# A change to a kernel

A Trainium2 kernel in raw Bass. Each change is traced through the code before it is run; then its result is given, and at the end why.

## The inputs

From the reference program:

~~~python
kernel_name = 'mk_adaln_d1_jaxref_r8_5d3679'
~~~

The reference program's inputs, by name, type and shape:

~~~text
L0_attn_x: float32 [4, 1024, 256]
L0_attn_ln1_w: float32 [256]
L0_attn_in_proj_w: float32 [4256, 256]
L0_attn_conv_w: float32 [2176, 1, 4]
L0_attn_conv_b: float32 [2176]
L0_attn_A_log: float32 [32]
L0_attn_D_param: float32 [32]
L0_attn_dt_bias: float32 [32]
L0_attn_mnorm_w: float32 [2048]
L0_attn_out_proj_w: float32 [256, 2048]
L0_attn_ln2_w: float32 [256]
L0_attn_mlp_in_w: float32 [2048, 256]
L0_attn_mlp_out_w: float32 [256, 1024]
L0_ffn_weight: float32 [256, 256]
L0_ffn_rram_variation: float32 [256, 256]
L0_c: float32 [4, 256]
L0_wmod: float32 [256, 1536]
~~~

## The kernel

This version passes the check below. Parts that the changes do not touch are left out, as marked.

~~~python
from contextlib import ExitStack
import concourse.bass as bass
from concourse import mybir
F32 = mybir.dt.float32
F32R = mybir.dt.float32r
BF16 = mybir.dt.bfloat16
ALU = mybir.AluOpType
ACT = mybir.ActivationFunctionType
P = 128
HID = 256
KH = HID // P
BATCH, SEQ = 4, 1024
HEADS, HD, NS = 32, 64, 64
DIN = HEADS * HD
TAPS = 4
INTER = 1024
EPS = 1e-5
T = 512
CH = 128
NC = T // CH
IPB = SEQ // T
NI = BATCH * IPB
YT = DIN // P
TPS = 2
HPS = 2 * TPS
SPI = YT // TPS
SPB = SPI * IPB
NSTEP = SPB * BATCH
WT = 2 + 2 * YT
MOD = 6 * HID
THX, SCX, THW, SCW = 0.33, 0.5, 0.2, 0.6
def wait(eng, sem, value):
    if isinstance(value, int) and value <= 0:
        return
    eng.wait_ge(sem, value)
def wait_apart(eng, sem, value):
    if not isinstance(value, int):
        value = eng.to_reg(value)
        eng.wait_ge(sem, 1)
    eng.wait_ge(sem, value)
def mamba_phase(nc, x, w_in, ln1, conv_w, conv_b, a_log, d_par, dt_bias, w_out, mnorm, c_t, w_mod,
                h_dram, o_dram, mod_dram):
    ctx = ExitStack()
    with ctx:
        def sb(name, shape, dt=F32):
            return ctx.enter_context(nc.sbuf_tensor(name, shape, dt))
        def sem(name):
            return ctx.enter_context(nc.semaphore(name))
        inject = sb("inject", [P, NC, CH])
        ident = inject[:, 0, :]
# ... lines 51 to 55 left out
        w_o = sb("w_o", [P, YT, HID])
# ... lines 57 to 82 left out
        a_t = hs[:, :, 1 * HEADS:2 * HEADS]
# ... lines 84 to 101 left out
        yb = sb("yb", [P, YT, T])
        sq = sb("sq", [P, T])
        acc = sb("acc", [P, T])
        o_acc = sb("o_acc", [P, NC, HID])
# ... lines 106 to 111 left out
        pj = [ctx.enter_context(nc.psum_tensor(f"pj{i}", [P, T], F32)) for i in range(2)]
        da = [ctx.enter_context(nc.psum_tensor(f"da{i}", [P, T], F32)) for i in range(2)]
        yp = [ctx.enter_context(nc.psum_tensor(f"yp{i}", [P, T], F32)) for i in range(2)]
        ma = ctx.enter_context(nc.psum_tensor("ma", [P, T], F32))
        mb = ctx.enter_context(nc.psum_tensor("mb", [P, T], F32))
# ... lines 117 to 127 left out
        w_loaded = [sem(f"w_loaded{n}") for n in range(4)]
        def tile_count(i, idx):
            return WT * i + idx + 1
        class At:
            def __init__(self, b, j):
                self.k = SPB * b + j if not isinstance(b, int) or b else j
                self.js = j % SPB
                self.i = IPB * b + j // SPI if not isinstance(b, int) or b else j // SPI
                self.q = (j // SPI) % IPB
                self.st = j % SPI
                self.b = b
        block = ctx.enter_context(nc.Block())
        HEAD = 5
        TAIL = SPB + HEAD
        def run(eng, slot):
            for j in range(HEAD):
                slot(0, j)
            with eng.Fori(0, BATCH - 1) as b:
                for j in range(HEAD, HEAD + SPB):
                    slot(b, j)
            for j in range(HEAD, TAIL):
                slot(BATCH - 1, j)
        def exists(b, j, back):
            if isinstance(b, int):
                return 0 <= SPB * b + j - back < NSTEP
            return True
        def out_slot(b, j):
            at = At(b, j)
            if at.st == 6 and exists(b, j, 0):
                return True, 0, at.i
            if at.st == 2 and exists(b, j, SPI) :
                return True, 1, at.i - 1
            return None
        def blk_count(b, j):
            base = (2 * SPB + 2 * SPI) * b if not isinstance(b, int) or b else 0
            full = j // SPB
            js = j % SPB
            return base + (2 * SPB + 2 * SPI) * full + 2 * (js + 1) + 2 * max(0, js + 1 - SPI)
        @block.sync
        def _(sp):
            sp.sem_inc(s["o_stored"], 16)
            sp.dma_start(cs_t[:, :, :], c_t).then_inc(s["small_loaded"], 16)
            sp.dma_start(wm.rearrange("p (k n) -> p k n", k=KH), w_mod.rearrange("(k p) n -> p k n", p=P)
# ... lines 171 to 175 left out
            for n in range(WT // 2):
# ... lines 177 to 187 left out
                if n == 0:
                    for dst, src in ((cw[:, :, :], conv_w),
# ... lines 190 to 192 left out
                                     (mn_c[:, :], mnorm)):
                        sp.dma_start(dst, src).then_inc(s["small_loaded"], 16)
            sp.dma_start(w_o[:, :, :], w_out.rearrange("(t p) n -> p t n", p=P)).then_inc(s["wo_loaded"], 16)
            def store_h(i):
                sp.wait_ge(s["h_done"], 2 * i + 2)
                sp.dma_start(h_dram[bass.ds(i * T, T), :].rearrange("(c p) n -> p c n", p=P), xt[:, :, :]
                             ).then_inc(s["h_stored"], 16)
            store_h(0)
            def slot(b, j):
# ... lines 202 to 216 left out
                if at.st == 4 and exists(b, j, 5):
                    if not isinstance(b, int) or b or j >= SPI:
                        sp.wait_ge(s["o_scaled"], 4 * at.i)
                        sp.dma_start(o_dram[bass.ds((at.i - 1) * T, T), :].rearrange("(c p) n -> p c n", p=P),
                                     o_acc[:, :, :]).then_inc(s["o_stored"], 16)
            run(sp, slot)
            sp.wait_ge(s["o_stored"], 16 * (NI + 1))
            sp.wait_ge(s["h_stored"], 16 * NI)
        @block.gpsimd
        def _(pool):
# ... lines 227 to 233 left out
            pool.affine_select(out=inject[:, :, :], in_=inject[:, :, :], compare_op=ALU.not_equal, fill=1.0, base=0,
                               pattern=[[0, NC], [-1, CH]], channel_multiplier=1).then_inc(s["consts"], 1)
            for r in range(3):
                third = select[32 * r:32 * r + 32, :, :]
                pool.wait_ge(s["consts"], 5 + r)
                pool.affine_select(out=third, in_=third, compare_op=ALU.not_equal, fill=1.0, base=0,
                                   pattern=[[-1, HEADS], [0, P // 2]], channel_multiplier=1).then_inc(s["consts"], 1)
            pool.wait_ge(s["consts"], 8)
            def norm_power(i):
                pool.wait_ge(s["ve_done"], i + 1)
                if not isinstance(i, int) or i:
                    pool.wait_ge(s["xn_done"], 4 * i)
                pool.tensor_tensor(rstd[:, :], ve[:, :], neg_half[:, :], ALU.pow).then_inc(s["rstd_done"], 1)
            def modulate(i, row, part):
                if part == 0:
                    pool.wait_ge(s["xn_done"], 4 * i + 4)
                    pool.wait_ge(s["row_loaded"], 16 * (row + 1))
                    pool.tensor_tensor(xt[:, :, :], xt[:, :, :], mod_row[:, 1:2, :].broadcast_to([P, NC, HID]), ALU.mult
                                       ).then_inc(s["h_done"], 1)
                else:
                    pool.wait_ge(s["h_done"], 2 * i + 1)
                    pool.tensor_tensor(xt[:, :, :], xt[:, :, :], mod_row[:, 0:1, :].broadcast_to([P, NC, HID]), ALU.add
                                       ).then_inc(s["h_done"], 1)
            def rms_power(i):
                pool.wait_ge(s["ms_done"], i + 1)
                if not isinstance(i, int) or i:
                    pool.wait_ge(s["hs_done"], 4 * i)
                pool.tensor_tensor(r1[:, :], ms[:, :], neg_half[:, :], ALU.pow).then_inc(s["r1_done"], 1)
# ... lines 262 to 265 left out
            def slot(b, j):
# ... lines 267 to 272 left out
                def decay_matrix(h):
                    d = dec[:, buf, h, :]
                    pool.tensor_tensor(d, d, g_s[:, m.q, :, :].rearrange("p c t -> p (c t)"), ALU.mult
                                       ).then_inc(s["m_done"], 1)
                def add_squares(t):
                    o = At(b, j - 3)
                    wait_apart(pool, s["sq_done"], 2 * (k - 3) + t + 1)
                    if o.st == 0 and t == 0:
                        if not isinstance(b, int) or k >= SPI:
                            wait_apart(pool, s["q_ready"], o.i)
                        pool.tensor_copy(acc[:, :], sq[:, :]).then_inc(s["acc_done"], 1)
                    else:
                        pool.wait_ge(s["acc_done"], 2 * (k - 3) + t)
                        pool.tensor_tensor(acc[:, :], acc[:, :], sq[:, :], ALU.add).then_inc(s["acc_done"], 1)
                def gate(t):
                    o = At(b, j - 2)
                    pool.wait_ge(s["skip_done"], 2 * (k - 2) + t + 1)
                    pool.wait_ge(s["pj_taken"], tile_count(o.i, 4 + 4 * o.st + t))
                    ytile = yb[:, TPS * o.st + t, :]
                    pool.tensor_tensor(ytile, ytile, xc[:, o.js % 2, t, :], ALU.mult).then_inc(s["gate_done"], 1)
                if mid:
                    pool.wait_ge(s["g_taken"], m.i + 1)
# ... lines 295 to 304 left out
                if mid:
                    pool.wait_ge(s["wend_done"], 2 * k)
                    pool.wait_ge(s["xdt_done"], 2 * k)
                    if old:
                        pool.wait_ge(s["ds_ready"], k - 1)
# ... lines 310 to 334 left out
            def squares(i):
                act.wait_ge(s["h_done"], 2 * i + 2)
                for c in range(NC):
                    act.activation(hs[:, c, :], xt[:, c, :], ACT.Square, accum_out=ssq[:, c:c + 1]
                                   ).then_inc(s["ssq_done"], 1)
            def scale_h(i):
                act.wait_ge(s["r1_done"], i + 1)
                act.wait_ge(s["ssq_done"], 4 * i + 4)
                for c in range(NC):
                    act.activation(hs[:, c, :], xt[:, c, :], ACT.Copy, scale=r1[:, c:c + 1]).then_inc(s["hs_done"], 1)
# ... lines 345 to 360 left out
            def softplus_parts(i):
                act.wait_ge(s["a_done"], i + 1)
                act.activation(e_t[:, :, :], a_t[:, :, :], ACT.Exp, scale=-1.0).then_inc(s["e_done"], 1)
                act.wait_ge(s["e_done"], i + 1)
                act.activation(l_t[:, :, :], e_t[:, :, :], ACT.Ln, bias=1.0).then_inc(s["l_done"], 1)
# ... lines 366 to 437 left out
        def _(dve):
            def token_norm_a(i):
                dve.wait_ge(s["x_loaded"], 16 * (i + 1))
                for c in range(NC):
                    dve.bn_stats(stats[:, c, :], xt[:, c, :]).then_inc(s["bn_done"], 1)
                wait_apart(dve, s["bn_done"], 8 * i + 4)
                for c in range(NC):
                    dve.bn_aggr(mv[:, c, :], stats[:, c, :]).then_inc(s["bn_done"], 1)
                dve.wait_ge(s["bn_done"], 8 * i + 8)
                dve.tensor_scalar(ve[:, :], mv[:, :, 1], EPS, None, ALU.add).then_inc(s["ve_done"], 1)
            def token_norm_b(i):
                dve.wait_ge(s["rstd_done"], i + 1)
                for c in range(NC):
                    dve.tensor_scalar(xt[:, c, :], xt[:, c, :], mv[:, c, 0:1], rstd[:, c:c + 1], ALU.subtract, ALU.mult
                                      ).then_inc(s["xn_done"], 1)
            def token_ms(i):
                dve.wait_ge(s["ssq_done"], 4 * i + 4)
                dve.tensor_scalar(ms[:, :], ssq[:, :], 1.0 / HID, EPS, ALU.mult, ALU.add).then_inc(s["ms_done"], 1)
            token_norm_a(0)
            dve.wait_ge(s["small_loaded"], 16 * 9)
            dve.wait_ge(s["mod_ready"], 3)
            for n in range(3):
                dve.tensor_copy(mod_s[:, n * T:(n + 1) * T], [ma, mb, yp[0]][n][0:BATCH, :]).then_inc(s["mod_fix"], 1)
            dve.wait_ge(s["mod_fix"], 3)
            for o in (1, 4):
                dve.tensor_scalar(mod_s[:, o * HID:(o + 1) * HID], mod_s[:, o * HID:(o + 1) * HID], 1.0, None, ALU.add
                                  ).then_inc(s["mod_fix"], 1)
            for n, o in enumerate((2, 5)):
# ... lines 466 to 469 left out
                dve.wait_ge(s["mod_sign"], 3 * n + 1)
                dve.tensor_scalar(mag, mag, 0.25, None, ALU.max).then_inc(s["mod_sign"], 1)
                dve.tensor_scalar(sgn, g, 0.0, 2.0, ALU.is_ge, ALU.mult).then_inc(s["mod_sign"], 1)
                dve.wait_ge(s["mod_sign"], 3 * n + 3)
                dve.scalar_tensor_tensor(g, sgn, -1.0, mag, ALU.add, ALU.mult).then_inc(s["mod_fix"], 1)
            for n in range(WT // 2):
                dve.wait_ge(w_loaded[n % 4], 16 * (n // 4 + 1))
# ... lines 477 to 490 left out
            for t in range(YT):
                dve.tensor_scalar(w_o[:, t, :], w_o[:, t, :], mn_c[:, t:t + 1], None, ALU.mult).then_inc(s["wo_ready"], 1)
            def conv_pair(tiles, halo, taps, halo0, tap0, q, between=None):
                if q:
                    dve.wait_ge(halo, halo0)
                for n, (ch, rows, dst) in enumerate(tiles):
                    if q == 0:
                        dve.memset(raw[0:rows, n, 0:TAPS - 1], 0.0).then_inc(halo, 1)
                    else:
                        dve.tensor_copy(raw[0:rows, n, 0:TAPS - 1], tail[0:rows, ch, :]).then_inc(halo, 1)
                for k in range(TAPS - 1):
                    if between and k == TAPS - 2:
                        between()
                    for n, (ch, rows, dst) in enumerate(tiles):
                        dve.wait_ge(halo, halo0 + n + 1) if k == 0 else dve.wait_ge(taps, tap0 + 2 * (k - 1) + n + 1)
                        dve.scalar_tensor_tensor(dst, raw[0:rows, n, k:k + T], cw[0:rows, ch, k:k + 1], dst,
                                                 ALU.mult, ALU.add).then_inc(taps, 1)
                for n, (ch, rows, dst) in enumerate(tiles):
                    dve.tensor_copy(tail[0:rows, ch, :], raw[0:rows, n, T:T + TAPS - 1]).then_inc(halo, 1)
            def split_tokens(i):
                for kk, bank in ((0, mb), (1, pj[0])):
                    dve.wait_ge(s["ht_ready"], 2 * i + kk + 1)
                    wait(dve, s["pj_ready"], WT * i)
                    dve.tensor_copy(h_hi[:, kk, :], bank[:, :]).then_inc(s["hh_done"], 1)
                    dve.wait_ge(s["hh_done"], 2 * i + kk + 1)
                    dve.tensor_tensor(h_lo[:, kk, :], bank[:, :], h_hi[:, kk, :].bitcast(F32), ALU.subtract
                                      ).then_inc(s["hl_done"], 1)
            def time_step_input(i):
                dve.wait_ge(s["dtt_ready"], i + 1)
                dve.tensor_tensor(u_t[:, :, :], mb[:, 0:NC * HEADS].rearrange("p (c h) -> p c h", c=NC),
                                  dtb[:, :].unsqueeze(1).broadcast_to([P, NC, HEADS]), ALU.add).then_inc(s["u_done"], 1)
                dve.wait_ge(s["u_done"], i + 1)
                dve.scalar_tensor_tensor(a_t[:, :, :], u_t[:, :, :], -1.0, u_t[:, :, :], ALU.mult, ALU.max).then_inc(s["a_done"], 1)
            def conv_bc(i, q):
                dve.wait_ge(s["pj_taken"], tile_count(i, 1))
                conv_pair([(YT, P, cc[:, q, :]), (YT + 1, NS, bb[:, :])], s["bc_halo"], s["bc_tap"], 4 * i, 6 * i, q)
            def time_steps(i, q):
                c0 = 8 * i
                def link(n, ins):
                    ins.then_inc(s["dtc"], 1)
                    dve.wait_ge(s["dtc"], c0 + n)
                dve.wait_ge(s["l_done"], i + 1)
                link(1, dve.tensor_scalar(m_t[:, :, :], e_t[:, :, :], 1.0, 1.0, ALU.add, ALU.is_equal))
                dve.tensor_tensor(l_t[:, :, :], l_t[:, :, :], m_t[:, :, :], ALU.add).then_inc(s["dtc"], 1)
                link(3, dve.tensor_scalar(a_t[:, :, :], e_t[:, :, :], 1.0, 1.0, ALU.add, ALU.subtract))
                link(4, dve.tensor_tensor(a_t[:, :, :], a_t[:, :, :], m_t[:, :, :], ALU.add))
# ... lines 537 to 544 left out
            def decays(i, q, k):
                dve.wait_ge(s["dat_ready"], i + 1)
                dve.tensor_copy(tl[0:32, 0, :], mb[0:32, :]).then_inc(s["dat_taken"], 1)
                dve.wait_ge(s["dat_taken"], 6 * i + 1)
                for c in range(NC):
                    dve.tensor_tensor_scan(tl[0:32, 1, c * CH:(c + 1) * CH], tl[0:32, 0, c * CH:(c + 1) * CH], zero[:, :],
                                           1.0, ALU.mult, ALU.add).then_inc(s["dat_taken"], 1)
                dve.wait_ge(s["g_ready"], i + 1)
                dve.tensor_copy(g_s[:, q, :, :], pj[1][:, :].rearrange("p (c t) -> p c t", c=NC)
                                ).then_inc(s["g_taken"], 1)
                dve.wait_ge(s["dat_taken"], 6 * i + 5)
                dve.memset(tl[0:32, 0, 0::CH], 0.0).then_inc(s["dat_taken"], 1)
                dve.wait_ge(s["dat_taken"], 6 * i + 6)
                wait(dve, s["da_ready"], 6 * k)
                def link_part(n, ins):
                    ins.then_inc(s["parts_done"], 1)
                    dve.wait_ge(s["parts_done"], 5 * i + n)
                link_part(1, dve.tensor_copy(parts[0:32, :, :], tl[0:32, :, :]))
                link_part(2, dve.tensor_tensor(tl[32:64, :, :], tl[0:32, :, :], parts[0:32, :, :], ALU.subtract))
                link_part(3, dve.tensor_copy(parts[32:64, :, :], tl[32:64, :, :]))
                link_part(4, dve.tensor_tensor(tl[64:96, :, :], tl[32:64, :, :], parts[32:64, :, :], ALU.subtract))
                dve.tensor_copy(parts[64:96, :, :], tl[64:96, :, :]).then_inc(s["parts_done"], 1)
                dve.wait_ge(s["bt_ready"], i + 1)
                dve.tensor_copy(b_tok[:, q, :, :], mb[:, 0:NC * NS].rearrange("p (c n) -> p c n", c=NC)
                                ).then_inc(s["bt_taken"], 1)
# ... lines 570 to 572 left out
            def slot(b, j):
# ... lines 574 to 579 left out
                def scan_pair(ks, bs, pair):
                    for h in (2 * pair, 2 * pair + 1):
                        dve.wait_ge(s["da_ready"], 6 * ks + h + 1)
                        dve.tensor_tensor_scan(dec[:, bs, h, :], da[h % 2][:, :], inject[:, :, :].rearrange("p c t -> p (c t)"),
                                               0.0, ALU.mult, ALU.add).then_inc(s["scan_done"], 1)
                    dve.wait_ge(s["scan_done"], 4 * ks + 2 * pair + 2)
                    dve.tensor_copy(w_end[:, bs, :, 2 * pair:2 * pair + 2],
                                    dec[:, bs, 2 * pair:2 * pair + 2, CH - 1::CH].rearrange("p h c -> p c h")
                                    ).then_inc(s["wend_done"], 1)
                if mid:
                    scan_pair(k - 1, buf, 1)
                if out_slot(b, j - 1):
                    half, i = out_slot(b, j - 1)[1:]
                    for n, bank in ((0, mb), (1, pj[1])):
                        dve.wait_ge(s["o_ready"], 4 * i + 2 * half + n + 1)
                        dst = o_acc[:, 2 * n:2 * n + 2, :].rearrange("p c d -> p (c d)")
                        if half == 0:
                            dve.wait_ge(s["o_stored"], 16 * (i + 1))
                            dve.tensor_copy(dst, bank[:, :]).then_inc(s["o_taken"], 1)
                        else:
                            dve.tensor_tensor(dst, dst, bank[:, :], ALU.add).then_inc(s["o_taken"], 1)
                if at.st == 3 and exists(b, j, 4) and (not isinstance(b, int) or k >= SPI):
                    dve.wait_ge(s["q_ready"], at.i)
                    dve.tensor_scalar(o_ms[:, :], mb[:, 0:NC], 1.0 / DIN, EPS, ALU.mult, ALU.add).then_inc(s["oms_done"], 1)
                if new and at.st == 0:
                    time_steps(at.i, at.q)
                for t in range(TPS):
                    if old:
                        o = At(b, j - 2)
                        dve.wait_ge(s["y_ready"], 2 * (k - 2) + t + 1)
                        ch = TPS * o.st + t
                        dve.scalar_tensor_tensor(xc[:, o.js % 2, t, :], xc[:, o.js % 2, t, :], dpar[:, ch:ch + 1],
                                                 yp[t][:, :], ALU.mult, ALU.add).then_inc(s["skip_done"], 1)
                    if mid and t == 0:
                        for n, bank in ((0, mb), (1, ma)):
                            dve.wait_ge(s["xt_ready"], 2 * (k - 1) + n + 1)
                            dve.tensor_tensor(
                                xdt[:, buf, 2 * n:2 * n + 2, :].rearrange("p c (h d) -> p c h d", d=HD),
                                bank[:, :].rearrange("p (c h d) -> p c h d", c=2, d=HD),
                                dt_s[:, m.q, 2 * n:2 * n + 2, HPS * m.st:HPS * (m.st + 1)].unsqueeze(3
                                    ).broadcast_to([P, 2, HPS, HD]),
                                ALU.mult).then_inc(s["xdt_done"], 1)
                if mid:
                    for t in range(TPS):
                        dve.wait_ge(s["da_ready"], 6 * (k - 1) + HPS + t + 1)
                        if old:
                            dve.wait_ge(s["chain_done"], 8 * (k - 1))
                        dve.tensor_copy(p_end[:, t, :], da[t % 2][:, CH - 1::CH]).then_inc(s["pend_done"], 1)
                        dve.wait_ge(s["bc_ready"], 2 * m.i + 1)
                        dve.tensor_tensor(cp[:, t, :], da[t % 2][:, :], cc[:, m.q, :], ALU.mult).then_inc(s["cp_done"], 1)
                if new and at.st != 0:
                    scan_pair(k, at.js % 2, 0)
                def chain_states():
                    dve.wait_ge(s["ds_ready"], k)
                    dve.wait_ge(s["pend_done"], 2 * k)
                    if old:
                        dve.wait_ge(s["blk_done"], blk_count(b, j - 2))
                    for c in range(NC):
                        for t in range(TPS):
                            src = state[:, m.st, t, :] if c == 0 else s_ch[:, c - 1, t, :]
                            dst = state[:, m.st, t, :] if c == NC - 1 else s_ch[:, c, t, :]
                            add = ma[:, (c * TPS + t) * HD:(c * TPS + t + 1) * HD]
                            if c == NC - 1 and t == 0 and m.q:
                                dve.wait_ge(s["blk_done"], blk_count(b, j - 1) - 2)
                            if c == 0 and m.q == 0:
                                dve.tensor_copy(dst, add).then_inc(s["chain_done"], 1)
                            else:
                                if c:
                                    dve.wait_ge(s["chain_done"], 8 * (k - 1) + 2 * (c - 1) + t + 1)
                                dve.scalar_tensor_tensor(dst, src, p_end[:, t, c:c + 1], add, ALU.mult, ALU.add
                                                         ).then_inc(s["chain_done"], 1)
                if new:
                    dve.wait_ge(s["pj_taken"], tile_count(at.i, 2 + 4 * at.st + 1))
                    conv_pair([(TPS * at.st + t, P, xc[:, at.js % 2, t, :]) for t in range(TPS)],
                              s["halo_done"], s["conv_tap"], 4 * k, 6 * k, at.q, chain_states if mid else None)
                elif mid:
                    chain_states()
                if new and at.st == 0:
                    decays(at.i, at.q, k)
                    scan_pair(k, at.js % 2, 0)
                if at.st == 4 and exists(b, j, 5) and (not isinstance(b, int) or k >= SPI):
                    dve.wait_ge(s["ry_done"], at.i)
                    for c in range(NC):
                        dve.tensor_scalar(o_acc[:, c, :], o_acc[:, c, :], r_y[:, c:c + 1], None, ALU.mult
                                          ).then_inc(s["o_scaled"], 1)
                if nxt and at.st == 7:
                    split_tokens(at.i + 1)
                if nxt and at.st == 7:
                    time_step_input(at.i + 1)
                    conv_bc(at.i + 1, (at.q + 1) % IPB)
                if nxt and at.st == 2:
                    token_norm_a(at.i + 1)
# ... lines 672 to 677 left out
        def _(pe):
# ... lines 679 to 685 left out
            def project(i, idx, weights=0):
                wait(pe, s["pj_taken"], tile_count(i, idx) - 2)
                if weights:
                    pe.wait_ge(s["w_ready"], weights)
                cols = slice(idx * P, (idx + 1) * P)
                first = True
                for kk in range(KH):
                    for w, h in ((w_hi, h_hi), (w_hi, h_lo), (w_lo, h_hi)):
                        last = pe.matmul(pj[idx % 2][:, :], w[:, kk, cols], h[:, kk, :], start=first,
                                         stop=(kk == KH - 1 and w is w_lo))
                        first = False
                last.then_inc(s["pj_ready"], 1)
            def transpose_tokens(i):
                pe.wait_ge(s["hs_done"], 4 * i + 4)
                for kk, bank in ((0, mb), (1, pj[0])):
                    for c in range(NC):
                        last = pe.transpose(bank[:, c * CH:(c + 1) * CH], hs[:, c, kk * P:(kk + 1) * P], ident[:, :])
                    last.then_inc(s["ht_ready"], 1)
            def project_bc(i, weights=0):
                pe.wait_ge(s["hl_done"], 2 * i + 2)
                project(i, 0, weights)
                project(i, 1, weights)
            def transpose_dt(i):
                wait_apart(pe, s["dt_copied"], i + 1)
                for c in range(NC):
                    last = pe.transpose(mb[:, c * HEADS:(c + 1) * HEADS], tl[64:96, 0, c * CH:(c + 1) * CH],
                                        ident[64:96, 64:96])
                last.then_inc(s["dtt_ready"], 1)
            def spread_decay(m, h):
                head = HPS * m.st + h
                for half in range(2):
                    last = pe.matmul(da[h % 2][64 * half:64 * half + 64, :], select[:, head, :], parts[:, 0, :],
                                     start=True, stop=True)
                last.then_inc(s["da_ready"], 1)
# ... lines 720 to 723 left out
            def slot(b, j):
# ... lines 725 to 730 left out
                if first_run and k == HEAD - 1:
                    pe.wait_ge(s["wo_ready"], YT)
                def spread_product(t):
                    pe.wait_ge(s["scan_done"], 4 * (k - 1) + HPS - 1 + t)
                    pair = select[:, HPS * m.st + 2 * t:HPS * m.st + 2 * t + 2, :].rearrange("p h n -> p (h n)")
                    pe.matmul(da[t % 2][:, :], pair, parts[:, 1, :], start=True, stop=True
                              ).then_inc(s["da_ready"], 1)
                if old:
                    o = At(b, j - 2)
                    buf = o.js % 2
                    pe.wait_ge(s["m_done"], 4 * (k - 2) + 4)
                    pe.wait_ge(s["blk_done"], blk_count(b, j - 2))
                    pe.wait_ge(s["cp_done"], 2 * (k - 2) + 2)
                if at.st == 3 and exists(b, j, 4) and (not isinstance(b, int) or k >= SPI):
                    pe.wait_ge(s["acc_done"], 2 * SPI * at.i)
                    pe.wait_ge(s["o_taken"], 4 * at.i)
                    if mid:
                        pe.wait_ge(s["chain_done"], 8 * (k - 1))
                    for c in range(NC):
                        last = pe.matmul(mb[:, c:c + 1], acc[:, c * CH:(c + 1) * CH], ones[:, :], start=True, stop=True)
                    last.then_inc(s["q_ready"], 1)
                for t in range(TPS):
                    if old:
                        if exists(b, j, 3):
                            pe.wait_ge(s["skip_done"], 2 * (k - 3) + t + 1)
# ... lines 756 to 764 left out
                        last.then_inc(s["y_ready"], 1)
                    if t == 0 and mid:
                        pe.wait_ge(s["x_ready"], 2 * (k - 1) + 2)
                        if old:
                            pe.wait_ge(s["chain_done"], 8 * (k - 1))
                        if new and at.st == 0:
                            pe.wait_ge(s["u_done"], at.i + 1)
                        if m.st == 0:
                            pe.wait_ge(s["bt_taken"], m.i + 1)
                        if out_slot(b, j - 1):
                            half, i = out_slot(b, j - 1)[1:]
                            pe.wait_ge(s["o_taken"], 4 * i + 2 * half + 1)
                        if at.st == 3 and exists(b, j, SPI):
                            pe.wait_ge(s["oms_done"], at.i)
                        for n, bank in ((0, mb), (1, ma)):
                            for c in range(2):
                                for t in range(TPS):
                                    last = pe.transpose(bank[:, (c * TPS + t) * P:(c * TPS + t + 1) * P],
                                                        xc[:, m.js % 2, t, (2 * n + c) * CH:(2 * n + c + 1) * CH], ident[:, :])
                            last.then_inc(s["xt_ready"], 1)
                        spread_product(0)
                        spread_product(1)
                def project_tile(n):
                    idx = 2 + 4 * at.st + n
                    weights = 0
                    if first_run and k < HEAD:
                        weights = WT if k == HEAD - 1 else 2 * (idx // 2 + 1)
                    project(at.i, idx, weights)
                def spread_two(h0):
                    for h in (h0, h0 + 1):
                        if h0:
                            pe.wait_ge(s["scan_done"], 4 * k + h - 1)
                        elif mid:
                            pe.wait_ge(s["cp_done"], 2 * (k - 1) + h + 1)
                        spread_decay(at, h)
                if new:
                    project_tile(0)
                    if at.st != 0:
                        spread_two(0)
                    if out_slot(b, j - 1):
                        half, i = out_slot(b, j - 1)[1:]
                        pe.wait_ge(s["o_taken"], 4 * i + 2 * half + 2)
                    if exists(b, j, 1) and m.st == 0:
                        pe.wait_ge(s["g_taken"], m.i + 1)
                    project_tile(1)
                if new and at.st == 0:
                    if mid:
                        wait_apart(pe, s["xdt_done"], 2 * (k - 1) + 1)
                    else:
                        pe.wait_ge(s["u_done"], 1)
                    pe.wait_ge(s["da_exp"], at.i + 1)
                    for c in range(NC):
                        last = pe.transpose(mb[0:HEADS, c * CH:(c + 1) * CH], a_t[:, c, :], ident[:, :])
                    last.then_inc(s["dat_ready"], 1)
                if mid:
                    pe.wait_ge(s["xw_done"], k)
                    pe.wait_ge(s["bt_taken"], m.i + 1)
                    for c in range(NC):
                        for half in range(2):
                            last = pe.matmul(
                                ma[64 * half:64 * half + 64, c * TPS * HD:(c + 1) * TPS * HD].rearrange("p (t d) -> p t d", d=HD),
                                b_tok[:, m.q, c, :],
                                xw[:, c, :].rearrange("p (t e d) -> p t e d", t=TPS, e=2)[:, :, half, :],
                                start=True, stop=True)
                    last.then_inc(s["ds_ready"], 1)
                if new:
                    project_tile(2)
                if new:
                    project_tile(3)
                if new and at.st == 0:
                    i = at.i
                    wait_apart(pe, s["dat_taken"], 6 * i + 1)
                    pe.wait_ge(s["bc_ready"], 2 * i + 2)
                    for c in range(NC):
                        last = pe.transpose(mb[:, c * NS:(c + 1) * NS], bb[:, c * CH:(c + 1) * CH], ident[0:NS, 0:NS])
                    last.then_inc(s["bt_ready"], 1)
                    pe.wait_ge(s["pj_taken"], tile_count(i, 5))
                    for c in range(NC):
                        last = pe.matmul(pj[1][:, c * CH:(c + 1) * CH], bb[:, c * CH:(c + 1) * CH],
                                         cc[0:NS, at.q, c * CH:(c + 1) * CH], start=True, stop=True)
                    last.then_inc(s["g_ready"], 1)
                if nxt and at.st == 7:
                    wait_apart(pe, s["xdt_done"], 2 * (k - 1) + 1)
                    pe.wait_ge(s["pj_taken"], tile_count(at.i, 4 + 4 * at.st))
                    transpose_tokens(at.i + 1)
                    project_bc(at.i + 1)
                    transpose_dt(at.i + 1)
                if new:
                    if at.st == 0:
                        pe.wait_ge(s["parts_done"], 5 * (at.i + 1))
                        spread_two(0)
                    spread_two(2)
                if out_slot(b, j):
                    half, i = out_slot(b, j)[1:]
                    pe.wait_ge(s["gate_done"], 2 * SPI * i + SPI * (half + 1))
                    for n, bank in ((0, mb), (1, pj[1])):
                        if n == 0 and mid:
                            pe.wait_ge(s["xdt_done"], 2 * (k - 1) + 1)
                        if n == 1 and new:
                            pe.wait_ge(s["pj_taken"], tile_count(at.i, 5 + 4 * at.st))
                        for c in range(2):
                            for t in range(YT // 2):
                                tt = YT // 2 * half + t
                                last = pe.matmul(bank[:, c * HID:(c + 1) * HID], yb[:, tt, (2 * n + c) * CH:(2 * n + c + 1) * CH],
                                                 w_o[:, tt, :], start=(t == 0), stop=(t == YT // 2 - 1))
                        last.then_inc(s["o_ready"], 1)
            run(pe, slot)
def mlp_phase(nc, x, w_up, w_dn, ln2, w_ff, rram, h_dram, o_dram, mod_dram, out):
    ctx = ExitStack()
    with ctx:
        def sb(name, shape, dt=F32):
            return ctx.enter_context(nc.sbuf_tensor(name, shape, dt))
        def pb(name):
            return ctx.enter_context(nc.psum_tensor(name, [P, T], F32))
        KI = INTER // P
        ident = sb("ident2", [P, P])
# ... lines 881 to 906 left out
        mid = sb("mid", [P, 2, T])
# ... lines 908 to 923 left out
        s = {n: ctx.enter_context(nc.semaphore("m_" + n)) for n in (
# ... lines 925 to 930 left out
        def run(eng, slot):
            slot(0, 0, 0)
            with eng.Fori(0, BATCH - 1) as b:
                for j in range(1, 1 + IPB):
                    slot(IPB * b + j, j, b)
            for j in range(1, 1 + IPB):
                slot(IPB * (BATCH - 1) + j, j, BATCH - 1)
        def known(i):
            return isinstance(i, int)
        def has(i):
            return not known(i) or 0 <= i < NI
        @block.sync
        def _(sp):
            def tokens(dram, i):
                return dram[bass.ds(i * T, T), :].rearrange("(c p) n -> p c n", p=P)
            def load_block(i, j):
                sp.dma_start(x1[:, j % 2, :, :], tokens(o_dram, i)).then_inc(s["o_loaded"], 16)
                sp.dma_start(hb[:, :, :], tokens(h_dram, i)).then_inc(s["h_loaded"], 16)
            def load_x(i, j):
                sp.dma_start(xb[:, j % 2, :, :], tokens(x, i)).then_inc(s["x_loaded"], 16)
            def load_rows(row):
                both = mod_dram.rearrange("b (g m n) -> b g m n", g=2, m=3)[bass.ds(row, 1), :, 2, :]
                sp.dma_start(rows[:, :, :], both.broadcast_to([P, 2, HID])).then_inc(s["row_loaded"], 16)
# ... lines 954 to 990 left out
        def _(pool):
            pool.memset(ident[:, :], 0.0).then_inc(s["const_set"], 1)
            pool.memset(neg_half[:, :], -0.5).then_inc(s["consts"], 1)
            pool.wait_ge(s["const_set"], 1)
# ... lines 995 to 997 left out
            def residual(i, j):
                pool.wait_ge(s["o_loaded"], 16 * (i + 1))
                pool.wait_ge(s["h_loaded"], 16 * (i + 1))
                pool.tensor_tensor(x1[:, j % 2, :, :], x1[:, j % 2, :, :], hb[:, :, :], ALU.add).then_inc(s["x1_done"], 1)
            def rms_power(i):
                pool.wait_ge(s["ms_done"], i + 1)
                pool.tensor_tensor(r2[:, :], ms[:, :], neg_half[:, :], ALU.pow).then_inc(s["r2_done"], 1)
# ... lines 1005 to 1028 left out
            def squares(i, j):
                act.wait_ge(s["x1_done"], i + 1)
                if j:
                    act.wait_ge(s["bt_ready"], 2 * i)
                for c in range(NC):
                    act.activation(x1r[:, c, :], x1[:, j % 2, c, :], ACT.Square, accum_out=ssq[:, c:c + 1]
                                   ).then_inc(s["ssq_done"], 1)
            def scale(i, j):
                act.wait_ge(s["r2_done"], i + 1)
                act.wait_ge(s["ssq_done"], 4 * i + 4)
                for c in range(NC):
                    act.activation(x1r[:, c, :], x1[:, j % 2, c, :], ACT.Copy, scale=r2[:, c:c + 1]
                                   ).then_inc(s["x1r_done"], 1)
# ... lines 1042 to 1070 left out
            def mean_square(i):
                dve.wait_ge(s["ssq_done"], 4 * i + 4)
                dve.tensor_scalar(ms[:, :], ssq[:, :], 1.0 / HID, EPS, ALU.mult, ALU.add).then_inc(s["ms_done"], 1)
# ... lines 1074 to 1103 left out
            def split_tokens(i):
                for kk in range(KH):
                    dve.wait_ge(s["bt_ready"], 2 * i + kk + 1)
                    dve.tensor_copy(t_hi[:, kk, :], mi[kk][:, :]).then_inc(s["t_head"], 1)
                    dve.wait_ge(s["t_head"], 2 * i + kk + 1)
                    dve.tensor_tensor(t_lo[:, kk, :], mi[kk][:, :], t_hi[:, kk, :].bitcast(F32), ALU.subtract
                                      ).then_inc(s["t_ready"], 1)
# ... lines 1111 to 1163 left out
            def rest(i, n, t):
                dve.wait_ge(s["head_done"], n + 1)
                dve.tensor_tensor(m_lo[:, t, :], mid[:, t % 2, :], m_hi[:, t, :].bitcast(F32), ALU.subtract
                                  ).then_inc(s["rest_done"], 1)
# ... lines 1168 to 1171 left out
            def transpose_tokens(i):
                pe.wait_ge(s["x1r_done"], 4 * i + 4)
                for kk in range(KH):
                    for c in range(NC):
                        last = pe.transpose(mi[kk][:, c * CH:(c + 1) * CH], x1r[:, c, kk * P:(kk + 1) * P], ident[:, :])
                    last.then_inc(s["bt_ready"], 1)
# ... lines 1178 to 1240 left out
def adaln_mamba_block(nc, x, w_in, ln1, conv_w, conv_b, a_log, d_par, dt_bias, w_out, mnorm, c_t, w_mod,
                      w_up, w_dn, ln2, w_ff, rram, out):
    h_dram = nc.dram_tensor("h_scratch", [BATCH * SEQ, HID], F32).ap()
    o_dram = nc.dram_tensor("o_scratch", [BATCH * SEQ, HID], F32).ap()
    mod_dram = nc.dram_tensor("mod_scratch", [BATCH, MOD], F32).ap()
    mamba_phase(nc, x, w_in, ln1, conv_w, conv_b, a_log, d_par, dt_bias, w_out, mnorm, c_t, w_mod,
                h_dram, o_dram, mod_dram)
    mlp_phase(nc, x, w_up, w_dn, ln2, w_ff, rram, h_dram, o_dram, mod_dram, out)
def kernel(**inputs):
# ... lines 1250 to 1253 left out
    def by_channel(v):
        return v.reshape((-1, P) + v.shape[1:]).swapaxes(0, 1)
# ... lines 1256 to 1258 left out
    for st in range(SPI):
# ... lines 1260 to 1284 left out
    args = [nc.dram_tensor(name, v.shape, F32, kind="ExternalInput").ap() for name, v in arrays.items()]
    out = nc.dram_tensor("out", (BATCH * SEQ, HID), F32, kind="ExternalOutput").ap()
# ... lines 1287 to 1290 left out
~~~

## The check

Each version is built for the chip and then run in the instruction-level simulator with its race detector on. The run must end, and the outputs must be finite and agree with the reference within bounds. A version can fail by a data race, a semaphore race, a deadlock, NaN or inf, wrong values, a read of memory that it has not written, or a refusal by the build. The simulator fills memory that was never written with NaN and refuses most reads of bytes that still belong to an earlier tile.

## Change 1, to the kernel above

~~~diff
--- before.py
+++ after.py
@@ -151,13 +151,16 @@
             if isinstance(b, int):
                 return 0 <= SPB * b + j - back < NSTEP
             return True
-        def out_slot(b, j):
+        def out_piece(b, j):
             at = At(b, j)
-            if at.st == 6 and exists(b, j, 0):
-                return True, 0, at.i
-            if at.st == 2 and exists(b, j, SPI) :
-                return True, 1, at.i - 1
+            if at.st >= 5:
+                return (0, at.st - 5, at.i) if exists(b, j, 0) else None
+            if exists(b, j, SPI):
+                return (0, 3, at.i - 1) if at.st == 0 else (1, at.st - 1, at.i - 1)
             return None
+        def piece_count(b, j):
+            half, c, i = out_piece(b, j)
+            return 2 * NC * i + NC * half + c + 1
         def blk_count(b, j):
             base = (2 * SPB + 2 * SPI) * b if not isinstance(b, int) or b else 0
             full = j // SPB
@@ -588,16 +591,6 @@
                                     ).then_inc(s["wend_done"], 1)
                 if mid:
                     scan_pair(k - 1, buf, 1)
-                if out_slot(b, j - 1):
-                    half, i = out_slot(b, j - 1)[1:]
-                    for n, bank in ((0, mb), (1, pj[1])):
-                        dve.wait_ge(s["o_ready"], 4 * i + 2 * half + n + 1)
-                        dst = o_acc[:, 2 * n:2 * n + 2, :].rearrange("p c d -> p (c d)")
-                        if half == 0:
-                            dve.wait_ge(s["o_stored"], 16 * (i + 1))
-                            dve.tensor_copy(dst, bank[:, :]).then_inc(s["o_taken"], 1)
-                        else:
-                            dve.tensor_tensor(dst, dst, bank[:, :], ALU.add).then_inc(s["o_taken"], 1)
                 if at.st == 3 and exists(b, j, 4) and (not isinstance(b, int) or k >= SPI):
                     dve.wait_ge(s["q_ready"], at.i)
                     dve.tensor_scalar(o_ms[:, :], mb[:, 0:NC], 1.0 / DIN, EPS, ALU.mult, ALU.add).then_inc(s["oms_done"], 1)
@@ -648,17 +641,29 @@
                                     dve.wait_ge(s["chain_done"], 8 * (k - 1) + 2 * (c - 1) + t + 1)
                                 dve.scalar_tensor_tensor(dst, src, p_end[:, t, c:c + 1], add, ALU.mult, ALU.add
                                                          ).then_inc(s["chain_done"], 1)
+                def take_piece():
+                    half, c, i = out_piece(b, j)
+                    dve.wait_ge(s["o_ready"], piece_count(b, j))
+                    if half == 0:
+                        if c == 0:
+                            dve.wait_ge(s["o_stored"], 16 * (i + 1))
+                        dve.tensor_copy(o_acc[:, c, :], mb[:, 0:HID]).then_inc(s["o_taken"], 1)
+                    else:
+                        dve.tensor_tensor(o_acc[:, c, :], o_acc[:, c, :], mb[:, 0:HID], ALU.add).then_inc(s["o_taken"], 1)
                 if new:
                     dve.wait_ge(s["pj_taken"], tile_count(at.i, 2 + 4 * at.st + 1))
                     conv_pair([(TPS * at.st + t, P, xc[:, at.js % 2, t, :]) for t in range(TPS)],
                               s["halo_done"], s["conv_tap"], 4 * k, 6 * k, at.q, chain_states if mid else None)
                 elif mid:
                     chain_states()
+                if out_piece(b, j):
+                    take_piece()
                 if new and at.st == 0:
                     decays(at.i, at.q, k)
                     scan_pair(k, at.js % 2, 0)
                 if at.st == 4 and exists(b, j, 5) and (not isinstance(b, int) or k >= SPI):
                     dve.wait_ge(s["ry_done"], at.i)
+                    dve.wait_ge(s["o_taken"], 2 * NC * at.i)
                     for c in range(NC):
                         dve.tensor_scalar(o_acc[:, c, :], o_acc[:, c, :], r_y[:, c:c + 1], None, ALU.mult
                                           ).then_inc(s["o_scaled"], 1)
@@ -743,7 +748,7 @@
                     pe.wait_ge(s["cp_done"], 2 * (k - 2) + 2)
                 if at.st == 3 and exists(b, j, 4) and (not isinstance(b, int) or k >= SPI):
                     pe.wait_ge(s["acc_done"], 2 * SPI * at.i)
-                    pe.wait_ge(s["o_taken"], 4 * at.i)
+                    pe.wait_ge(s["o_taken"], piece_count(b, j - 1))
                     if mid:
                         pe.wait_ge(s["chain_done"], 8 * (k - 1))
                     for c in range(NC):
@@ -771,9 +776,8 @@
                             pe.wait_ge(s["u_done"], at.i + 1)
                         if m.st == 0:
                             pe.wait_ge(s["bt_taken"], m.i + 1)
-                        if out_slot(b, j - 1):
-                            half, i = out_slot(b, j - 1)[1:]
-                            pe.wait_ge(s["o_taken"], 4 * i + 2 * half + 1)
+                        if out_piece(b, j - 1):
+                            pe.wait_ge(s["o_taken"], piece_count(b, j - 1))
                         if at.st == 3 and exists(b, j, SPI):
                             pe.wait_ge(s["oms_done"], at.i)
                         for n, bank in ((0, mb), (1, ma)):
@@ -801,21 +805,9 @@
                     project_tile(0)
                     if at.st != 0:
                         spread_two(0)
-                    if out_slot(b, j - 1):
-                        half, i = out_slot(b, j - 1)[1:]
-                        pe.wait_ge(s["o_taken"], 4 * i + 2 * half + 2)
                     if exists(b, j, 1) and m.st == 0:
                         pe.wait_ge(s["g_taken"], m.i + 1)
                     project_tile(1)
-                if new and at.st == 0:
-                    if mid:
-                        wait_apart(pe, s["xdt_done"], 2 * (k - 1) + 1)
-                    else:
-                        pe.wait_ge(s["u_done"], 1)
-                    pe.wait_ge(s["da_exp"], at.i + 1)
-                    for c in range(NC):
-                        last = pe.transpose(mb[0:HEADS, c * CH:(c + 1) * CH], a_t[:, c, :], ident[:, :])
-                    last.then_inc(s["dat_ready"], 1)
                 if mid:
                     pe.wait_ge(s["xw_done"], k)
                     pe.wait_ge(s["bt_taken"], m.i + 1)
@@ -827,10 +819,31 @@
                                 xw[:, c, :].rearrange("p (t e d) -> p t e d", t=TPS, e=2)[:, :, half, :],
                                 start=True, stop=True)
                     last.then_inc(s["ds_ready"], 1)
+                if out_piece(b, j):
+                    half, c, i = out_piece(b, j)
+                    pe.wait_ge(s["gate_done"], 2 * SPI * i + SPI * (half + 1))
+                    if mid:
+                        pe.wait_ge(s["xdt_done"], 2 * (k - 1) + 1)
+                    else:
+                        pe.wait_ge(s["o_taken"], piece_count(b, j - 1))
+                    for t in range(YT // 2):
+                        tt = YT // 2 * half + t
+                        last = pe.matmul(mb[:, 0:HID], yb[:, tt, c * CH:(c + 1) * CH], w_o[:, tt, :],
+                                         start=(t == 0), stop=(t == YT // 2 - 1))
+                    last.then_inc(s["o_ready"], 1)
                 if new:
                     project_tile(2)
                 if new:
                     project_tile(3)
+                if new and at.st == 0:
+                    if out_piece(b, j):
+                        wait_apart(pe, s["o_taken"], piece_count(b, j))
+                    else:
+                        pe.wait_ge(s["u_done"], 1)
+                    pe.wait_ge(s["da_exp"], at.i + 1)
+                    for c in range(NC):
+                        last = pe.transpose(mb[0:HEADS, c * CH:(c + 1) * CH], a_t[:, c, :], ident[:, :])
+                    last.then_inc(s["dat_ready"], 1)
                 if new and at.st == 0:
                     i = at.i
                     wait_apart(pe, s["dat_taken"], 6 * i + 1)
@@ -844,7 +857,7 @@
                                          cc[0:NS, at.q, c * CH:(c + 1) * CH], start=True, stop=True)
                     last.then_inc(s["g_ready"], 1)
                 if nxt and at.st == 7:
-                    wait_apart(pe, s["xdt_done"], 2 * (k - 1) + 1)
+                    wait_apart(pe, s["o_taken"], piece_count(b, j))
                     pe.wait_ge(s["pj_taken"], tile_count(at.i, 4 + 4 * at.st))
                     transpose_tokens(at.i + 1)
                     project_bc(at.i + 1)
@@ -854,20 +867,6 @@
                         pe.wait_ge(s["parts_done"], 5 * (at.i + 1))
                         spread_two(0)
                     spread_two(2)
-                if out_slot(b, j):
-                    half, i = out_slot(b, j)[1:]
-                    pe.wait_ge(s["gate_done"], 2 * SPI * i + SPI * (half + 1))
-                    for n, bank in ((0, mb), (1, pj[1])):
-                        if n == 0 and mid:
-                            pe.wait_ge(s["xdt_done"], 2 * (k - 1) + 1)
-                        if n == 1 and new:
-                            pe.wait_ge(s["pj_taken"], tile_count(at.i, 5 + 4 * at.st))
-                        for c in range(2):
-                            for t in range(YT // 2):
-                                tt = YT // 2 * half + t
-                                last = pe.matmul(bank[:, c * HID:(c + 1) * HID], yb[:, tt, (2 * n + c) * CH:(2 * n + c + 1) * CH],
-                                                 w_o[:, tt, :], start=(t == 0), stop=(t == YT // 2 - 1))
-                        last.then_inc(s["o_ready"], 1)
             run(pe, slot)
 def mlp_phase(nc, x, w_up, w_dn, ln2, w_ff, rram, h_dram, o_dram, mod_dram, out):
     ctx = ExitStack()
~~~

### Trace

1. Diff in order.
 - `out_slot` becomes `out_piece`/`piece_count`: eight pieces per block, count 8·i + 4·half + c + 1.
 - DVE: the take of two banks at slot start goes. `take_piece` (reads `mb[:, 0:HID]`, writes `o_acc`, increments `o_taken`) comes after the conv/chain. An `o_taken` wait is added before scaling.
 - PE: `o_taken` waits are recounted at the q matmul and at the xt transposes; the wait before `project_tile(1)` is removed.
 - PE: the dat transposes move below `project_tile(3)`. One eight-matmul piece into `mb` comes after the ds matmuls. The st 7 wait becomes `o_taken`. The end-of-slot output block goes, and with it the use of `pj[1]` for output.

2. Schedule. SPB = 16, SPI = 8, NSTEP = 64, and k = 16b + j. The head runs k = 0..4, the loop k = 5..52, and the tail b = 3, j = 5..20, so k = 53..68. Pieces of block i fall at st 5, 6, 7 (half 0, c 0..2), then at st 0 of the next block (c 3), then at st 1..4 (half 1, c 0..3). For i = 0 that is k = 5..12, counts 1..8. For i = 7 it is k = 61..68, counts 57..64. Counts rise by one per slot, matching the single increment in `take_piece`.

3. First trip, k = 5, where j-1 = 4 and b is symbolic: `piece_count` gives 8(2b-1)+4+3+1 = 16b, which is 0 at b = 0 and already met. At k = 0, `exists(0, 0, 8)` is false, so dat takes the `u_done` 1 branch. At k = 8 it waits count 4, which that slot's take supplies.

4. Are the gated tiles ready? At k = 5 the wait is `gate_done` 8, and `gate` handles step k-2 = 3, whose last count is 2·3+2 = 8. At k = 9, half 1 waits 16, and step 7 ends at 16. The values fit; the pool's full order inside a slot is partly left out.

5. Is `yb` overwritten under a late piece? `gate` waits `tile_count(o.i, 4 + 4 * o.st + t)`, so yb tile 2·st+t comes from projection 4+4·st+t, that is from `project_tile(2)` and `(3)`. At st 0 the half-0 piece c 3 is issued before `project_tile(2)`. At st 4 the half-1 piece c 3 likewise precedes the write of tile 8. The Trainium skill's TensorE page says matmuls start and complete in program order, so the `pj_ready` of tile 2 implies the piece has finished. The writer's own lines are left out, but this order covers a writer that follows `pj_ready`.

6. Could the moved dat transposes deadlock at k = 8? PE issues ds, the piece, tiles 2 and 3, then waits `o_taken` 4. DVE reaches `take_piece` after conv (tiles 0, 1) and `chain_states` (ds), and before `decays`, which waits `dat_ready`. No printed edge points backwards.

7. `o_acc` reuse: the c 0 take at st 5 waits `o_stored` 16(i+1), and sync stores block i-1 after `o_scaled` at st 4. Scaling at st 4 waits `o_taken` 8·at.i, and that slot's own take reaches 8(i-1)+8 = 8i. Closed. Operands are legal: `mb` is the only PSUM input, and 256 fp32 columns fit one bank.

8. Bank `mb` in a middle slot, k = 11 (st 3). PE waits `o_taken` 6 and writes q into `mb[:, 0:4]`. DVE reads it into `o_ms` and increments `oms_done`. PE's xt part waits `oms_done` at.i and overwrites `mb`; DVE consumes it (`xdt_done` 2·10+1). The piece waits for that same count and then writes `mb[:, 0:256]`. Every reader is finished. At st 7 the hs transposes wait that slot's own take, and at st 0 dat does so. These close.

9. The last slots of the tail have no xt part. For k = 65..68, `mid` (step k-1; its definition is left out, but its uses are all of step k-1) is false, since `exists(3, j, 1)` needs k-1 < 64. What then stands between the q read and the piece at k = 67? There j = 19, st = 3, at.i = 6 + 2 = 8. `exists(3, 19, 4)` holds (63), so PE issues the q matmuls into `mb[:, 0:4]` after `o_taken` piece_count at j = 18: 56+4+1+1 = 62.

10. `if t == 0 and mid:` is false, so `pe.wait_ge(s["oms_done"], at.i)`, which lives inside it, is not issued. `new` is false too. `out_piece(3, 19)` passes `exists(3, 19, 8)` (59) and gives (1, 2, 7). The waits are `gate_done` 112+16 = 128 and, by the `else`, `o_taken` 62. The second was already met before q. The first is the last gate count of step 63, gated at slot 65, and the q matmuls waited `acc_done` 128, which comes from squares of that step's tiles. Neither waits for the DVE read that follows `q_ready` 8.

11. DVE at slot 67 waits `q_ready` 8, then reads `mb[:, 0:NC]` into `o_ms`, and only later in that slot takes piece 63. PE meanwhile starts the piece with `start=True` on `mb[:, 0:HID]`, which covers columns 0..3. The PE write and DVE read hit the same bytes and the same bank with no edge from `oms_done`. The Trainium skill's PSUM page says a TensorE write and a VectorE read on one bank and quadrant at once collide, with no arbitration by the hardware.

12. Could an omitted PE line close it? The printed PE text runs unbroken through the piece, except lines 756 to 764, inside `if old:` (step k-2 = 65, absent), and the definitions at 725 to 730. In the replaced version the last output matmuls were at k = 66, before q, and q waited for their take, so nothing wrote `mb` after q at 67. The hazard is new.

13. The neighbours hold. k = 65 waits count 60, whose take follows the xdt read of slot 64 on DVE. k = 66 waits 61. k = 68 waits 63, whose take follows the `o_ms` read in DVE order.

14. Weighing: counts, `yb`, `o_acc` and the dat order close on the printed lines. The one open place is the final st 3 slot, k = 67, where the piece can overwrite the q sums while DVE reads them. The missing order exists on every schedule, so the race detector should report it on `mb`; wrong `o_ms` values are only a possible consequence. The forecast is a data race.

Verdict before the run: it fails with a data race (chance of passing: 4 in 100).

### Result

The version failed with a data race.

~~~text
PsumBankConflict: PSUM bank conflict (core 0): DVE READ(mb) and the earlier PE WRITE(mb) both use PSUM bank 7, partitions 0-31, and nothing orders them: the earlier instruction is PE instruction #5502 and engine DVE is only synchronized with PE instructions through #5494.
Prior Instruction I-10774 :  PE Matmult out=[dt.float32@mb_set:[[512, 128], [1, 256]]] in=[dt.float32@w_o_set+3840:[[4096, 128], [1, 256]], dt.float32@yb_set+7936:[[8192, 128], [1, 128]]] start_tensor_calc=False stop_tensor_calc=True tile_size=(128, 128) tile_position=(0, 0)  update:S[o_ready]++1
Current Instruction I-6593 : DVE TensorScalarPtr wait:S[q_ready]>=8 out=[dt.float32@o_ms_set:[[4, 128], [1, 4]]] in=[dt.float32@mb_set:[[512, 128], [1, 4]], 0.00048828125, 0.00001] op0=AluOpType.mult reverse0=False op1=AluOpType.add reverse1=False apply_transpose=False is_tensor_scalar_addr=False is_scalar_tensor_tensor=False is_tensor_tensor_scan=False negate_second_output=False  update:S[oms_done]++1
~~~

## Trying a fix

Step 11 of the trace found this fault: PE #5502, the last matmul of piece 63 at k = 67, writes `mb[:, 0:HID]`, while DVE's read into `o_ms`, waiting only for `q_ready` >= 8, is ordered against PE through #5494. The piece's `else` branch needs the `oms_done` wait that step 10 shows skipped.

~~~diff
--- before.py
+++ after.py
@@ -827,4 +827,6 @@
                     else:
                         pe.wait_ge(s["o_taken"], piece_count(b, j - 1))
+                        if at.st == 3:
+                            pe.wait_ge(s["oms_done"], at.i)
                     for t in range(YT // 2):
                         tt = YT // 2 * half + t
~~~

At k = 67 `at.i` is 8, and the eighth `oms_done` increment comes from the very read in the message, so piece 63 now starts after it. DVE reaches that read with only `q_ready` 8 pending, which PE signals before the piece, so no cycle arises. Slots with `mid` keep their wait in the xt part. The tail pieces at k = 65, 66 and 68 follow the take before them. The remaining risk is a hidden fault in left-out lines or in the final values. Chance of passing: 91 in 100.

The patched version passed the check.

The run confirms that the added `oms_done` wait removes the reported conflict, that no deadlock follows and that the values agree; the patched version was not run on a chip. The patch cures the fault. The wait is issued only at k = 67, so it gives up just the overlap of that piece with the read into `o_ms`, and every part of the change stays.

## Why change 1 failed

The deciding rule is in the message and in the Trainium skill's PSUM page: a write and a read by two engines on one bank and quadrant need an order between them, because the hardware does not arbitrate. Before the change no output matmul wrote `mb` after the last q sums, so the skipped wait protected nothing there. The same overlap could give a collision error or wrong data on a chip too (not run).

The trace in hindsight. The forecast was right. Steps 9 to 11 decided it, and they hold.

Steps 4, 5, 9, 10 and 12 leaned partly on left-out lines: the pool's slot order, the writer of `yb`, the squares behind `acc_done`, and the definitions of `mid` and `old`. The patched version leaves those parts unchanged, so its pass supports steps 4 to 8 and 13 in the simulator. No second fault showed.

To carry over. When a PSUM write moves into a slot whose bank a reader on another engine also uses, check that the wait for that reader is issued in the last trips too, where the guard around it (`mid` here) turns false.
